# A change to a kernel

A Trainium2 kernel in raw Bass. Each change is traced through the code before it is run; then its result is given, and at the end why.

## The inputs

From the reference program:

~~~python
kernel_name = 'mk_adaln_d1_jaxref_r4_47b42b'
~~~

The reference program's inputs, by name, type and shape:

~~~text
L0_attn_input_: float32 [4, 512, 512]
L0_attn_in_proj_w: float32 [3136, 512]
L0_attn_conv1d_weight: float32 [2048, 1, 4]
L0_attn_conv1d_bias: float32 [2048]
L0_attn_z_bias: float32 [1024]
L0_attn_D: float32 [64]
L0_attn_out_proj_w: float32 [512, 1024]
L0_ffn_weight: float32 [512, 512]
L0_ffn_bias: float32 [512]
L0_c: float32 [4, 512]
L0_wmod: float32 [512, 3072]
~~~

## The kernel

This version passes the check below. Parts that the changes do not touch are left out, as marked.

~~~python
from contextlib import ExitStack
import concourse.bass as bass
from concourse import mybir
F32 = mybir.dt.float32
F32R = mybir.dt.float32r
ALU = mybir.AluOpType
ACT = mybir.ActivationFunctionType
P = 128
NB, L, D = 4, 512, 512
DI, NG, NS, NH = 1024, 8, 64, 64
HD = DI // NH
HG = NH // NG
# ... lines 13 to 20 left out
NT = 6
# ... lines 22 to 48 left out
def adaln_kernel(nc, x, w_in, conv_w, conv_b, z_bias, d_skip, w_out, w_ffn, b_ffn, cond, w_mod, out):
    with ExitStack() as ctx:
# ... lines 51 to 64 left out
        s.w_lo, s.w_place = overlaid(nc, ctx, "w_lo", [P, NT, KC, P])
# ... lines 66 to 74 left out
        s.w_hi, late = overlaid(nc, ctx, "w_hi", [P, NT, KC, P])
# ... lines 76 to 115 left out
    s.wabs, s.wdiag = s.att[:, 0, :], s.att[:, 1, :].rearrange("p (r n) -> p r n", r=4)
    s.wsta, s.wmv = sb("wsta", [P, 2, 6]), sb("wmv", [P, 2, 2])
    s.d_y = [sem(f"d_y{t}") for t in range(4)]
    s.d_x = [sem(f"d_x{t}") for t in range(4)]
    s.d_gate, s.d_bias = [sem(f"d_gate{b}") for b in range(NB)], sem("d_bias")
    s.w_abs, s.w_stats, s.w_mean, s.w_diag, s.w_step, s.w_sign, s.al_pe, s.al_done = (
        sem(n) for n in ("w_abs", "w_stats", "w_mean", "w_diag", "w_step", "w_sign", "al_pe", "al_done"))
def tile_rows(gp, t):
    if t < 2:
        return (2 * gp + t) * P
    if t < 4:
        return gp * P + (DI if t == 2 else DI + NG * NS)
    return (2 * gp + t - 4) * P + DI + 2 * NG * NS
def prologue(nc, s, x, w_in, conv_w, conv_b, z_bias, d_skip, cond, w_mod):
    with ExitStack() as ctx:
        def sb(name, shape, dt=F32):
            return ctx.enter_context(nc.sbuf_tensor("p_" + name, shape, dt))
        def sem(name):
            return ctx.enter_context(nc.semaphore("p_" + name))
        scT = sb("scT", [P, KC, NB])
        wm = sb("wm", [P, 2, KC, D])
        xt, xn = sb("xt", [P, 4, D]), sb("xn", [P, 2, D])
        st, mv, rstd = sb("st", [P, 2, 6]), sb("mv", [P, 2, 2]), sb("rstd", [P, 2, 2])
        half = sb("half", [P, 1])
        hf = sb("hf", [P, 2, L])
        stage = sb("stage", [R_ALL, 2 * HG * Q])
        lstage = sb("lstage", [R_ALL, 2 * U_TOK])
        wa_hi, wa_lo = sb("wa_hi", [P, KC, 192], F32R), sb("wa_lo", [P, KC, 192], F32R)
        wraw, wst = sb("wraw", [P, 2, D]), sb("wst", [P, 2, 2 * P])
        rows, rabs, rsg = sb("rows", [NB, 2, D]), sb("rabs", [NB, 2, D]), sb("rsg", [NB, 2, D])
        c4, th4, sc4 = rsg[:, 0, :], rabs[:, 0, :], rabs[:, 1, :]
        chunk_on = sb("chunk_on", [P, L])
        dcol = sb("dcol", [P, 1])
        R_, E_, DEN, SV, TT_, PL, DT, TMP = [sb(f"a{i}", [P, 2, L]) for i in range(8)]
        cde = sb("cde", [P, 2, NC])
        wa_raw = TMP[0:NH, 0, :]
        d_c, d_wa, d_small, d_scr, d_gate = sem("d_c"), sem("d_wa"), sem("d_small"), sem("d_scr"), sem("d_gate")
        d_x, d_wm, d_w = [sem(f"d_x{i}") for i in range(4)], [sem(f"d_wm{i}") for i in range(2)], [sem(f"d_w{i}") for i in range(2)]
        konst, kcopy = sem("konst"), sem("kcopy")
        sc_ready, sct_pe, sct_ready = sem("sc_ready"), sem("sct_pe"), sem("sct_ready")
        th_ready, mod_pe, mod_ready = sem("th_ready"), sem("mod_pe"), sem("mod_ready")
        gate_abs, gate_v, gate_ready = sem("gate_abs"), sem("gate_v"), sem("gate_ready")
        ln_bn, ln_st, ln_eps, ln_rs, ln_n = sem("ln_bn"), sem("ln_st"), sem("ln_eps"), sem("ln_rs"), sem("ln_n")
        t_pe, h_hi, h_act = sem("t_pe"), sem("h_hi"), sem("h_act")
        h_lo = [sem("h_lo_pool"), sem("h_lo_dve")]
        wa_pe, wa_act, wa_dve, gpc_half = sem("wa_pe"), sem("wa_act"), sem("wa_dve"), sem("gpc_half")
        wt_pe, w_act, w_pool = sem("wt_pe"), sem("w_act"), sem("w_pool")
        a_pe, we_pe, we_ev = sem("a_pe"), sem("we_pe"), sem("we_ev")
        a_exp, a_act, a_v, a_pool = ([sem(f"{n}{i}") for i in range(2)] for n in ("a_exp", "a_act", "a_v", "a_pool"))
        N_SMALL = 10 + 2
        A_SUM, A_END, A_LO, A_DD = 17, 18, 19, 21
        B_HI, B_EA, B_CD, B_WE, B_NEG = 1, 2, 3, 4, 5
        SEC = [1, 0, 4, 3, 2, 5]
        MOD, DTB, GATE, WB, WE = (s.bank[6], s.bank[2]), s.bank[0:2], s.bank[3:5], s.bank[5:7], (s.bank[7], s.bank[0])
        block = ctx.enter_context(nc.Block())
        @block.sync
        def _(sp):
            wmv = w_mod.rearrange("(k p) n -> p k n", p=P)
            xv = x.rearrange("b (t p) d -> (b t) p d", p=P)
            def load_x(i):
                if i >= 4:
                    sp.wait_ge(ln_n, i - 3)
                sp.dma_start(xt[:, i % 4, :], xv[i]).then_inc(d_x[i % 4], 16)
            def load_section(n):
                if n >= 2:
                    sp.wait_ge(mod_pe, n - 1)
                sp.dma_start(wm[:, n % 2, :, :], wmv[:, :, SEC[n] * D:(SEC[n] + 1) * D]).then_inc(d_wm[n % 2], 16)
            def load_weights(t):
                if t >= 2:
                    sp.wait_ge(wt_pe, 2 * (t - 2) + 2)
                sp.dma_start(wraw[:, t % 2, :], w_in[tile_rows(0, t):tile_rows(0, t) + P, :]).then_inc(d_w[t % 2], 16)
            sp.dma_start(c4, cond).then_inc(d_c, 16)
            load_section(0)
            load_x(0)
            load_x(1)
            load_section(1)
            load_x(2)
            load_x(3)
            sp.dma_start(wa_raw, w_in[2 * DI + 2 * NG * NS:, :]).then_inc(d_wa, 16)
            for i in range(4, 16):
                load_x(i)
            load_section(2)
            load_section(3)
            for t in range(NT):
                load_weights(t)
            load_section(4)
            load_section(5)
            for pb in range(2):
                rows2 = slice(pb * P, pb * P + P)
                sp.wait_ge(a_v[pb], A_DD)
                sp.dma_start(s.dd_d[rows2, :], DEN[:, pb, :]).then_inc(d_scr, 16)
                sp.wait_ge(a_v[pb], A_LO)
                sp.dma_start(s.a_d[0, rows2, :], E_[:, pb, :]).then_inc(d_scr, 16)
                sp.dma_start(s.a_d[1, rows2, :], SV[:, pb, :]).then_inc(d_scr, 16)
                sp.wait_ge(a_act[pb], B_NEG)
                sp.dma_start(s.na_d[0, rows2, :], R_[:, pb, :]).then_inc(d_scr, 16)
                sp.wait_ge(a_pool[pb], 1)
                sp.dma_start(s.na_d[1, rows2, :], PL[:, pb, :]).then_inc(d_scr, 16)
                sp.dma_start(s.ea_d[rows2, :], TT_[:, pb, :]).then_inc(d_scr, 16)
                for q in range(2):
                    b = 2 * pb + q
                    with nc.allow_non_contiguous_dma(reason="a few decays per head"):
                        sp.dma_start(s.cd_d[:, b * NC:(b + 1) * NC], cde[64 * q:64 * q + 64, pb, :]).then_inc(d_scr, 16)
            sp.wait_ge(gate_ready, 2)
            sp.dma_start(s.g_d.rearrange("g b d -> b g d"), rows[:, :, :]).then_inc(d_gate, 16)
            sp.wait_ge(d_scr, 16 * 16)
            sp.wait_ge(d_gate, 16)
        @block.gpsimd
        def _(pool):
            pool.memset(half[:, :], -0.5).then_inc(konst, 1)
            pool.wait_ge(konst, 1)
            pool.memset(s.ident[:, :], 0.0).then_inc(konst, 1)
            pool.wait_ge(konst, 2)
            pool.affine_select(out=s.ident[:, :], in_=s.ident[:, :], compare_op=ALU.not_equal, fill=1.0,
                               base=0, pattern=[[-1, P]], channel_multiplier=1).then_inc(konst, 1)
            pool.wait_ge(konst, 3)
            pool.memset(wa_hi[:, :, :].bitcast(F32), 0.0).then_inc(konst, 1)
            pool.wait_ge(konst, 4)
            pool.memset(wa_lo[:, :, :].bitcast(F32), 0.0).then_inc(konst, 1)
            def low_part(n):
                b, k = n // KC, n % KC
                pool.wait_ge(h_act, n + 1)
                pool.tensor_tensor(s.h_lo[:, b, k, :], hf[:, n % 2, :], s.h_hi[:, b, k, :].bitcast(F32),
                                   ALU.subtract).then_inc(h_lo[0], 1)
            def decay_constants():
                pool.memset(stage[:, :], 0.0).then_inc(konst, 1)
                pool.wait_ge(konst, 6)
                pool.memset(lstage[0:64, :], 0.0).then_inc(konst, 1)
                pool.wait_ge(konst, 7)
                pool.memset(lstage[64:R_ALL, :], 1.0).then_inc(konst, 1)
                pool.wait_ge(konst, 8)
                pool.memset(chunk_on[:, :], 1.0).then_inc(konst, 1)
                mrow = stage[0:64, :].rearrange("p (h s) -> p h s", s=Q)
                pool.wait_ge(konst, 9)
                pool.affine_select(out=mrow, in_=mrow, compare_op=ALU.is_ge, fill=-BIG,
                                   base=0, pattern=[[0, 2 * HG], [1, Q]], channel_multiplier=-1).then_inc(konst, 1)
                lrow = lstage[0:64, :].rearrange("p (r z) -> p r z", z=Q)
                pool.wait_ge(konst, 10)
                pool.affine_select(out=lrow, in_=lrow, compare_op=ALU.not_equal, fill=1.0,
                                   base=0, pattern=[[0, 4], [-1, Q]], channel_multiplier=1).then_inc(konst, 1)
                drow = stage[64:80, :].rearrange("p (q h s) -> p q h s", q=2, h=HG)
                pool.wait_ge(konst, 11)
                pool.affine_select(out=drow, in_=drow, compare_op=ALU.not_equal, fill=1.0,
                                   base=0, pattern=[[0, 2], [-1, HG], [0, Q]], channel_multiplier=1).then_inc(konst, 1)
                pool.wait_ge(konst, 12)
                pool.affine_select(out=drow, in_=drow, compare_op=ALU.not_equal, fill=1.0,
                                   base=-HG, pattern=[[0, 2], [-1, HG], [0, Q]], channel_multiplier=1).then_inc(konst, 1)
                ones = lstage[64:R_ALL, :].rearrange("p (q c z) -> p q c z", q=2, c=2)
                even, odd = ones[:, :, 0, :], ones[:, :, 1, :]
                pool.wait_ge(konst, 13)
                pool.affine_select(out=even, in_=even, compare_op=ALU.is_ge, fill=0.0,
                                   base=17, pattern=[[0, 2], [0, Q]], channel_multiplier=-1).then_inc(konst, 1)
                pool.wait_ge(konst, 14)
                pool.affine_select(out=odd, in_=odd, compare_op=ALU.is_ge, fill=0.0,
                                   base=-18, pattern=[[0, 2], [0, Q]], channel_multiplier=1).then_inc(konst, 1)
                cmv = chunk_on[:, :].rearrange("p (c q) -> p c q", q=Q)
                pool.wait_ge(konst, 15)
                pool.affine_select(out=cmv, in_=cmv, compare_op=ALU.not_equal, fill=0.0,
                                   base=0, pattern=[[0, NC], [1, Q]], channel_multiplier=0).then_inc(konst, 1)
            for i in range(16 + 5):
                if i < 16:
                    pool.wait_ge(ln_st, i + 1)
                    if i >= 2:
                        pool.wait_ge(ln_n, i - 1)
                    pool.tensor_scalar(rstd[:, i % 2, 0:1], mv[:, i % 2, 1:2], EPS, None, ALU.add).then_inc(ln_eps, 1)
                    pool.wait_ge(ln_eps, i + 1)
                    pool.tensor_tensor(rstd[:, i % 2, 1:2], rstd[:, i % 2, 0:1], half[:, :], ALU.pow).then_inc(ln_rs, 1)
                if i >= 5 and i % 2 == 1:
                    low_part(i - 5)
            pool.wait_ge(konst, 5)
# ... lines 286 to 290 left out
            def weights(n):
                t, w = n // 2, slice(2 * (n % 2), 2 * (n % 2) + 2)
                pool.wait_ge(w_act, n + 1)
                pool.tensor_tensor(s.w_lo[:, t, w, :], wst[:, n % 2, :].rearrange("p (k r) -> p k r", k=2),
                                   s.w_hi[:, t, w, :].bitcast(F32), ALU.subtract).then_inc(w_pool, 1)
            for pb in range(2):
                for n in range(NT * pb, NT * pb + NT):
                    weights(n)
# ... lines 299 to 416 left out
                link(pb, dve.reciprocal(den, dt))
                linked(pb)
                link(pb, dve.tensor_scalar(den, den, dcol[:, 0:1], None, ALU.mult))
                assert done[pb] == A_DD
            modulation(2)
            modulation(3)
            dve.wait_ge(gate_abs, 2)
            for n in range(2):
                dve.tensor_scalar(rsg[:, n, :], GATE[n][0:NB, :], 0.0, 2.0, ALU.is_ge, ALU.mult).then_inc(gate_v, 1)
            dve.wait_ge(gate_v, 2)
            dve.tensor_scalar(rsg[:, :, :], rsg[:, :, :], -1.0, None, ALU.add).then_inc(gate_v, 1)
            dve.tensor_scalar(rabs[:, :, :], rabs[:, :, :], 0.25, None, ALU.max).then_inc(gate_v, 1)
            dve.wait_ge(gate_v, 4)
            for n in range(2):
                dve.tensor_tensor(rows[:, n, :], rsg[:, n, :], rabs[:, n, :], ALU.mult).then_inc(gate_ready, 1)
        @block.scalar
        def _(act):
            cwv = conv_w.rearrange("(g p) o k -> p g (o k)", p=P)
            cbv = conv_b.rearrange("(g p o) -> p g o", p=P, o=1)
            zbv = z_bias.rearrange("(g p o) -> p g o", p=P, o=1)
            dv = d_skip.rearrange("(h o) -> h o", o=1)
            act.wait_ge(d_c, 16)
            act.activation(th4, c4, ACT.Tanh, scale=0.5).then_inc(th_ready, 1)
            with nc.allow_non_contiguous_dma(reason="small vectors laid out by partition"):
                for t in range(4):
                    n = slice(t, 8, 2) if t < 2 else slice(4 * t, 4 * t + 4)
                    o = t * (KS + 1)
                    act.dma_start(s.gpc[:, :, o:o + KS], cwv[:, n, :]).then_inc(d_small, 16)
                    act.dma_start(s.gpc[:, :, o + KS:o + KS + 1], cbv[:, n, :]).then_inc(d_small, 16)
                for t in range(2):
                    act.dma_start(s.gpc[:, :, 20 + t:21 + t], zbv[:, t:8:2, :]).then_inc(d_small, 16)
                act.dma_start(dcol[0:64, :], dv).then_inc(d_small, 16)
                act.dma_start(dcol[64:128, :], dv).then_inc(d_small, 16)
            act.wait_ge(konst, 5)
            act.wait_ge(wa_pe, 1)
            act.activation(wa_hi[:, :, 64:128], s.bank[5][:, 0:KC * NH].rearrange("p (k h) -> p k h", k=KC),
                           ACT.Copy).then_inc(wa_act, 1)
            act.wait_ge(mod_ready, 2)
            def make_h(n):
                b, k = n // KC, n % KC
                act.wait_ge(t_pe, 4 * b + 4)
                scale, bias = s.mod_t[:, 0, k, b:b + 1], s.mod_t[:, 1, k, b:b + 1]
                act.activation(s.h_hi[:, b, k, :], s.bank[4 * (b % 2) + k][:, :], ACT.Identity, scale=scale, bias=bias).then_inc(h_hi, 1)
                if n >= 2:
                    act.wait_ge(h_lo[n % 2], n // 2)
                act.activation(hf[:, n % 2, :], s.bank[4 * (b % 2) + k][:, :], ACT.Identity, scale=scale, bias=bias).then_inc(h_act, 1)
            def softplus_inputs(pb):
                act.wait_ge(a_v[pb], 1)
                act.activation(E_[:, pb, :], DTB[pb][:, :], ACT.Abs).then_inc(a_exp[pb], 1)
                act.wait_ge(a_exp[pb], 1)
                act.activation(E_[:, pb, :], E_[:, pb, :], ACT.Exp, scale=-1.0).then_inc(a_exp[pb], 1)
            def decays(pb):
                act.wait_ge(a_v[pb], A_SUM)
                act.activation(E_[:, pb, :].bitcast(F32R), PL[:, pb, :], ACT.Copy).then_inc(a_act[pb], 1)
                act.activation(TT_[:, pb, :], PL[:, pb, :], ACT.Exp).then_inc(a_act[pb], 1)
                act.activation(cde[:, pb, :], PL[:, pb, :].rearrange("p (c q) -> p c q", q=Q)[:, :, Q - 1], ACT.Exp)\
                   .then_inc(a_act[pb], 1)
                act.wait_ge(a_v[pb], A_END)
                act.activation(TMP[:, pb, :], TMP[:, pb, :], ACT.Exp).then_inc(a_act[pb], 1)
                act.wait_ge(a_act[pb], B_HI)
                act.activation(R_[:, pb, :], E_[:, pb, :], ACT.Copy, scale=-1.0).then_inc(a_act[pb], 1)
            def end_decays(pb):
                act.wait_ge(we_pe, pb + 1)
                for i in range(UPS):
                    act.activation(s.wend[:, :, 2 * pb:2 * pb + 2, i, :],
                                   WE[pb][:, i * P:(i + 1) * P].rearrange("p (q g h) -> p g q h", q=2, g=GP),
                                   ACT.Copy).then_inc(we_ev, 1)
            def weights(n):
                t, hh = n // 2, n % 2
                act.wait_ge(wt_pe, n + 1)
                act.activation(s.w_hi[:, t, 2 * hh:2 * hh + 2, :],
                               WB[hh][:, 0:2 * P].rearrange("p (k r) -> p k r", k=2), ACT.Copy)
                if n >= 2:
                    act.wait_ge(w_pool, n - 1)
                act.activation(wst[:, hh, :], WB[hh][:, 0:2 * P], ACT.Copy).then_inc(w_act, 1)
            for n in range(16):
                make_h(n)
            softplus_inputs(0)
            softplus_inputs(1)
            act.wait_ge(konst, 16)
# ... lines 497 to 506 stand in the diff
                act.wait_ge(mod_pe, 5 + n)
                act.activation(rabs[:, n, :], GATE[n][0:NB, :], ACT.Abs).then_inc(gate_abs, 1)
        @block.tensor
        def _(pe):
            pe.wait_ge(sc_ready, 1)
            pe.wait_ge(konst, 3)
            for k in range(KC):
                ins = pe.transpose(s.bank[4][:, k * NB:(k + 1) * NB], sc4[:, k * P:(k + 1) * P], s.ident[0:NB, 0:NB])
            ins.then_inc(sct_pe, 1)
            def section(n):
                pe.wait_ge(d_wm[n % 2], 16 * (n // 2 + 1))
                if n >= 2:
                    pe.wait_ge(mod_ready, 2)
                for m in range(KC):
                    for k in range(KC):
                        ins = pe.matmul(MOD[n // 2][:, (n * KC + m) * NB:(n * KC + m + 1) * NB],
                                        wm[:, n % 2, k, m * P:(m + 1) * P], scT[:, k, :],
                                        start=(k == 0), stop=(k == KC - 1))
                ins.then_inc(mod_pe, 1)
            def turn(i):
                b = i // 4
                pe.wait_ge(ln_n, i + 1)
                if i == 4:
                    pe.wait_ge(mod_ready, 2)
                    pe.wait_ge(wa_dve, 1)
                if b >= 2 and i % 4 == 0:
                    pe.wait_ge(h_act, 4 * (b - 1))
                for k in range(KC):
                    ins = pe.transpose(s.bank[4 * (b % 2) + k][:, (i % 4) * P:(i % 4 + 1) * P], xn[:, i % 2, k * P:(k + 1) * P],
                                       s.ident[:, :])
                ins.then_inc(t_pe, 1)
            def dt_inputs(pb):
                pe.wait_ge(wa_dve, 1)
                for i in range(2):
                    pe.wait_ge(h_lo[i], 4 * pb + 4)
                n = 0
                for q in range(2):
                    b, w = 2 * pb + q, slice(64 - 64 * q, 192 - 64 * q)
                    for k in range(KC):
                        for wt, h in ((wa_hi, s.h_hi), (wa_hi, s.h_lo), (wa_lo, s.h_hi)):
                            ins = pe.matmul(DTB[pb][:, :], wt[:, k, w], h[:, b, k, :],
                                            start=(n == 0), stop=(n == 23))
                            n += 1
                ins.then_inc(a_pe, 1)
            def end_decays(pb):
                pe.wait_ge(a_act[pb], B_WE)
                for i in range(UPS):
                    ins = pe.transpose(WE[pb][:, i * P:(i + 1) * P], TMP[:, pb, i * P:(i + 1) * P], s.ident[:, :])
                ins.then_inc(we_pe, 1)
            pe.wait_ge(sct_ready, 1)
            section(0)
            section(1)
            pe.wait_ge(d_wa, 16)
            for k in range(KC):
                ins = pe.transpose(s.bank[5][:, k * NH:(k + 1) * NH], wa_raw[:, k * P:(k + 1) * P],
                                   s.ident[0:NH, 0:NH])
            ins.then_inc(wa_pe, 1)
            for i in range(4):
                turn(i)
            for i in range(4, 16):
                turn(i)
            pe.wait_ge(h_act, 12)
            dt_inputs(0)
            dt_inputs(1)
# ... lines 571 to 577 stand in the diff
                    pe.wait_ge(w_act, n - 1)
                for k in range(2):
# ... lines 580 to 591 stand in the diff
    pre = [(0, 0), (0, 1), (0, 2), (0, 3)]
    places = [(1, 0), (1, 1), (1, 2)]
    for n in range(STEPS - 1):
        places += [(n + 1, 3), (n, 5), (n + 2, 0), (n, 4), (n + 2, 1), (n + 2, 2)]
    places += [(STEPS - 1, 5), (STEPS - 1, 4)]
    order, at, end = list(pre), {}, {}
    for p, (n, t) in enumerate(places):
        if n >= STEPS:
            continue
        for part in range(2):
            half = 2 * p + part
            slot = 4 * (half // 3) + 1 + half % 3
            at[slot] = (len(order), part)
        end[len(order)] = slot
        order.append((n, t))
    return order, at, end
TILES, PART_AT, TILE_END = tile_order()
TILE_NO = {nt: k for k, nt in enumerate(TILES)}
CONVS = [sum(t < 4 for _, t in TILES[:k]) for k in range(len(TILES) + 1)]
CONV_LAG = {0: 1, 1: 2, 2: 1, 3: 2}
TANH_LAG = {0: 3, 1: 4, 2: 3, 3: 4, 4: 2, 5: 2}
SILU_LAG = {0: 4, 1: 4, 2: 4, 3: 5, 4: 2, 5: 3}
def due(slot, lag):
    return [k for k, end in TILE_END.items() if TILES[k][1] in lag and end + lag[TILES[k][1]] == slot + 8]
W_ORDER = [0, 1, 2, 3, 5, 4]
W_AT = {16 + 15: 0, 32: 1, 35: 2, 36: 3, 39: 4, 40: 5, 43: 6, 44: 7, 59: 8, 60: 9, 63: 10, 64: 11}
NWP, NWO, NWF = 12 * (GP - 1), 16, 8
OUT_UNIT = 50
def piece_at(slot):
    gp, r = slot // 64, slot % 64
    if r == 0 and gp > 0:
        return (gp - 1) * 12 + 11
    if r in W_AT and gp < GP - 1:
        return gp * 12 + W_AT[r]
    j = (slot - 4 * OUT_UNIT - 3) // 4 * 2 + (slot % 4 == 0)
    if slot >= 4 * OUT_UNIT + 3 and slot % 4 in (3, 0) and j < NWO + NWF:
        return NWP + j
    return None
TAIL_AT = {246: (0, 0), 247: (0, 1), 249: (0, 2), 250: (0, 3), 251: (1, 0), 253: (1, 1), 254: (1, 2), 255: (1, 3)}
def main_part(nc, s, outer, x, w_in, w_out, w_ffn, b_ffn):
    with ExitStack() as ctx:
        def sb(name, shape, dt=F32):
            return ctx.enter_context(nc.sbuf_tensor("m_" + name, shape, dt))
        def sem(name):
            return outer.enter_context(nc.semaphore("m_" + name))
        m_ = Shared()
        xs, Bt = sb("xs", [P, 2, 2, L]), sb("Bt", [P, 2, L])
        Ct = sb("Ct", [P, 2, 2, L])
        cv = sb("cv", [P, 3, L])
        wraw = sb("wraw", [P, 2, D])
        wst = sb("wst", [P, 2, 2 * P])
        cd = sb("cd", [P, GP, HG, NB * NC])
        ea, dd = sb("ea", [P, 2, 2, L]), sb("dd", [P, 2, L])
        gate = sb("gate", [P, 2, L])
        M = sb("M", [P, 2, 2, HG * Q])
        Xp = sb("Xp", [P, 2, 2 * HG, 32])
        Xw = sb("Xw", [P, 2, HG * HD])
        BTs = sb("BTs", [P, P])
        S, S1 = sb("S", [P, 4, HG * HD]), sb("S1", [P, 2, HG * HD])
        y1 = sb("y1", [P, 2, 2, L])
        t1 = sb("t1", [P, 2, L])
        A, DB, XT, GB, YS = s.bank[0:3], s.bank[3], s.bank[4], s.bank[5], s.pair
        cd_ready, zeroed = sem("cd_ready"), sem("zeroed")
        rl_ready, ea_ready, wraw_ready = ([sem(f"{n}{i}") for i in range(2)] for n in ("rl_ready", "ea_ready", "wraw_ready"))
        dd_ready = sem("dd_ready")
        in_done, lin_done, tap_done, conv_done, tanh_done, silu_done = (
            sem(n) for n in ("in_done", "lin_done", "tap_done", "conv_done", "tanh_done", "silu_done"))
        d_done, exp_done, xt_done, xp_done, xw_done, bt_done, bt_read, g_done, m_done = (
            sem(n) for n in ("d_done", "exp_done", "xt_done", "xp_done", "xw_done", "bt_done", "bt_read", "g_done", "m_done"))
        yd_done, st_done, yo_done, s_part, s_new, yo_scaled, y1_done = (
            sem(n) for n in ("yd_done", "st_done", "yo_done", "s_part", "s_new", "yo_scaled", "y1_done"))
        t1_done, t2_done, y_out, y_stored = (sem(n) for n in ("t1_done", "t2_done", "y_out", "y_stored"))
        w_pe, w_copied, w_lo_done = sem("w_pe"), sem("w_copied"), sem("w_lo_done")
        ones_ready = sem("ones_ready")
        LAST = STEPS - 1
        NP = NWP + NWO + NWF
        m_.in_done, m_.silu_done, m_.exp_done, m_.m_done, m_.yd_done, m_.xt_done, m_.t1_done = (
            in_done, silu_done, exp_done, m_done, yd_done, xt_done, t1_done)
        m_.g_done, m_.yo_done, m_.y_out, m_.y_stored, m_.w_lo_done, m_.w_copied, m_.d_done = (
            g_done, yo_done, y_out, y_stored, w_lo_done, w_copied, d_done)
# ... lines 672 to 691 left out
        def sync(sp, tail):
# ... lines 693 to 720 left out
            def load_weights(gp, i):
                t = W_ORDER[i]
                src = w_x[gp, t] if t < 2 else w_bc[t - 2, gp] if t < 4 else w_z[gp, t - 4]
                if gp > 1 or i >= 2:
                    sp.wait_ge(w_pe, (gp - 1) * 12 + 2 * (i - 2) + 2)
                sp.dma_start(wraw[:, i % 2, :], src).then_inc(wraw_ready[i % 2], 16)
# ... lines 727 to 741 left out
            for v in range(-2, NU):
# ... lines 743 to 753 left out
                if v >= 0 and n // NB < GP - 1:
                    gp, b = n // NB, n % NB
                    if (b, i) == (0, 3):
                        load_weights(gp + 1, 0)
                        load_weights(gp + 1, 1)
                    if (b, i) in ((2, 0), (2, 1), (2, 2), (2, 3)):
                        load_weights(gp + 1, i + 2)
# ... lines 761 to 782 left out
        def tensor(pe, tail):
# ... lines 784 to 856 left out
            def weights(i):
                raw, half = i // 2, i % 2
                if half == 0:
                    pe.wait_ge(wraw_ready[raw % 2], 16 * (raw // 2 + 1))
                    if i >= NWP + NWO:
                        pe.wait_ge(s.w_sign, (i - NWP - NWO) // 2 + 1)
                wait(pe, w_copied, i)
                for k in range(2):
                    ins = pe.transpose(XT[:, k * P:(k + 1) * P], wraw[:, raw % 2, (2 * half + k) * P:(2 * half + k + 1) * P],
                                       s.ident[:, :])
                ins.then_inc(w_pe, 1)
# ... lines 868 to 877 left out
            for v in range(-2, NU):
                u = v + 2
                for sl in range(4):
# ... lines 881 to 902 left out
                    if v >= 0 and piece_at(slot) is not None:
                        if sl == 3:
                            pe.wait_ge(xp_done, u + 1)
                        weights(piece_at(slot))
# ... lines 907 to 910 left out
        def scalar(act, tail):
# ... lines 912 to 938 left out
            def weights(i):
                half = i % 2
                turned = XT[:, 0:256].rearrange("p (k r) -> p k r", k=2)
                act.wait_ge(w_pe, i + 1)
                if i >= NWP + NWO:
                    act.wait_ge(in_done, TILE_NO[LAST - 1, 4] + 1)
                    act.activation(s.sign[:, 2 * half:2 * half + 2, rows_of(i)], turned, ACT.Copy).then_inc(w_copied, 1)
                    return
                wait(act, w_lo_done, i - 1)
                act.activation(high_of(i), turned, ACT.Copy)
                act.activation(wst[:, half, :], XT[:, 0:256], ACT.Copy).then_inc(w_copied, 1)
# ... lines 950 to 962 left out
            for v in range(-2, NU):
                u = v + 2
                for sl in range(4):
                    slot = 4 * v + sl
                    if slot >= 1 and piece_at(slot - 1) is not None:
                        weights(piece_at(slot - 1))
                    for k in due(slot, {t: 1 for t in range(NT)}):
# ... lines 970 to 1432 left out
~~~

## The check

Each version is built for the chip and then run in the instruction-level simulator with its race detector on. The run must end, and the outputs must be finite and agree with the reference within bounds. A version can fail by a data race, a semaphore race, a deadlock, NaN or inf, wrong values, a read of memory that it has not written, or a refusal by the build. The simulator fills memory that was never written with NaN and refuses most reads of bytes that still belong to an earlier tile.

## Change 1, to the kernel above

~~~diff
--- before.py
+++ after.py
@@ -497,10 +497,12 @@
             for i in range(2):
                 act.activation(s.R[:, i, :, :].rearrange("p q n -> p (q n)"), stage[:, :], ACT.Copy).then_inc(kcopy, 1)
                 act.activation(s.Lm[:, i, :, :].rearrange("p q n -> p (q n)"), lstage[:, :], ACT.Copy).then_inc(kcopy, 1)
-            for n in range(2 * NT):
+            for n in range(4):
                 weights(n)
             decays(0)
             decays(1)
+            for n in range(4, 2 * NT):
+                weights(n)
             end_decays(0)
             end_decays(1)
             for n in range(2):
@@ -571,7 +573,7 @@
             section(2)
             section(3)
             pe.wait_ge(h_act, 16)
-            for n in range(2 * NT):
+            def weights(n):
                 t, hh = n // 2, n % 2
                 pe.wait_ge(d_w[t % 2], 16 * (t // 2 + 1))
                 if n >= 2:
@@ -580,12 +582,16 @@
                     ins = pe.transpose(WB[hh][:, k * P:(k + 1) * P],
                                        wraw[:, t % 2, (2 * hh + k) * P:(2 * hh + k + 1) * P], s.ident[:, :])
                 ins.then_inc(wt_pe, 1)
+            for n in range(4):
+                weights(n)
             for n in range(2):
                 pe.wait_ge(d_wm[n], 48)
                 for k in range(KC):
                     ins = pe.matmul(GATE[n][0:NB, :], scT[:, k, :], wm[:, n, k, :],
                                     start=(k == 0), stop=(k == KC - 1))
                 ins.then_inc(mod_pe, 1)
+            for n in range(4, 2 * NT):
+                weights(n)
             for pb in range(2):
                 end_decays(pb)
 def tile_order():
~~~

### Trace

1. The diff, hunk by hunk.
- Scalar prologue: `weights(n)` for 0..11 is split into 0..3 before `decays(0)`, `decays(1)`, and 4..11 after them. It touches `s.w_hi`, `wst`, `WB` (banks 5, 6), `wt_pe`, `w_pool`, `w_act`.
- Tensor prologue, first part: the loop body becomes `def weights(n)`, with the same waits on `d_w`.
- Tensor prologue, second part: `weights` 0..3 run, then the two `GATE` matmul groups (banks 3, 4, waits on `d_wm`), then `weights` 4..11, then `end_decays`.

2. The function itself. In `weights(n)`, `t, hh = n // 2, n % 2`, so n=0..3 reads `wraw` slots 0, 0, 1, 1 and waits `d_w[0]` 16, 16, then `d_w[1]` 16, 16. For n=2 the wait is `w_act` 1, for n=3 it is 2. Across both loops n still runs 0..11 once each, so `wt_pe` would end at 12 as before. Nothing is lost in the definition.

3. Scalar's first four pieces. n=0 waits `wt_pe` 1 and raises `w_act` to 1; n=3 waits `wt_pe` 4 and `w_pool` 2, raising `w_act` to 4. The pool's `weights(0)` and `weights(1)` supply `w_pool` 2 after `w_act` 1 and 2. Some pool lines just before that loop are left out, but this part keeps its order from the passing version. Tensor's n=3 needs only `w_act` 2, so it can complete.

4. Do the moved gate matmuls have their operand? They wait `pe.wait_ge(d_wm[n], 48)`. Each `load_section` adds 16 to `d_wm[n % 2]`: sections 0, 2, 4 bring `d_wm[0]` to 16, 32, 48, and sections 1, 3, 5 do this for `d_wm[1]`. Reaching 48 on `d_wm[0]` therefore requires `load_section(4)` to have been issued and landed. The Trainium skill's DMA page says that the full increment means the data has landed, and that a semaphore wait for a DMA happens on the issuing sequencer before dispatch.

5. When does the sync queue issue `load_section(4)`? The printed order is `load_section(2)`, `load_section(3)`, `for t in range(NT): load_weights(t)`, `load_section(4)`, `load_section(5)`. With `NT = 6`, the guard `sp.wait_ge(wt_pe, 2 * (t - 2) + 2)` gives:
- t=0, 1: no wait.
- t=2: `wt_pe` 2.
- t=3: `wt_pe` 4.
- t=4: `wt_pe` 6.
- t=5: `wt_pe` 8.
Only then comes `load_section(4)`, with its own wait `mod_pe` 3, which `section(2)` meets.

6. How far is `wt_pe` when tensor reaches the gate wait? Only `weights` increments it, once per call, and calls 0..3 precede the wait: the value is 4. Sync passes t=3 and stops at t=4, needing 6. The fifth and sixth increments come from `weights(4)` and `weights(5)`, now behind the gate matmuls in tensor's stream. The gate wait needs `d_wm[0]` at 48, whose last 16 sits behind sync's stop. At that point `d_wm[0]` is 32. Each side waits for the other.

7. Could anything else release it? In the old order all 12 calls preceded the gate wait, so `wt_pe` could reach 8 and sync could proceed. The diff has no hunk in the sync block. `d_wm` is a prologue semaphore, raised in the printed code only by `load_section`; `wt_pe` is raised only by `weights`. The left-out pool and vector lines are unchanged, and an extra increment of 16 there would not fit the exact 16 per section count that sections 0..3 and the gates use.

8. Might another failure come earlier? Tensor's four transposes write `WB` banks 5 and 6 after `h_act` 16, as before. The gate matmuls never start, so banks 3 and 4 gain no new access. Scalar goes on to `decays(0)` and `decays(1)` sooner than before: they read `PL`, write `E_`, `TT_`, `cde`, `TMP` and `R_`, and keep their waits on `a_v` 17 and 18 and on `a_act`. These buffers are not shared with `wst` or `WB`. The moved scalar pieces 4..11 then stop at `wt_pe` 5, which never arrives.

9. Weighing. The cycle tensor (`d_wm[0]` 48) → sync (`wt_pe` 6) → tensor holds on every schedule, independent of timing. No printed line shows an earlier race or a new illegal operand. The forecast is a hang in the prologue.

Verdict before the run: it deadlocks (chance of passing: 2 in 100).

### Result

The version deadlocked.

~~~text
DeadlockException: Deadlock detected!
simulate(): machine quiescent with 63 timeline(s) still parked — deadlock:
  core 0 I-276: parked on SemWait { wait: SyncWait { sync_type: semaphore, id: 139, ant_name: Some("p_w_act"), wait_mode: sem_ge_imm, wait_value: Some(5), wait_reg: None }, receive_overhead_ns: 35 }
  core 0 I-555: parked on SemWait { wait: SyncWait { sync_type: semaphore, id: 121, ant_name: Some("p_gate_abs"), wait_mode: sem_ge_imm, wait_value: Some(2), wait_reg: None }, receive_overhead_ns: 7 }
[cut]
~~~

## Trying a fix

Step 6 found it. `p_w_act` at 5 is the pool's `weights(4)`, starved by scalar; `p_gate_abs` at 2 is the vector engine's wait. The message is cut before the cycle. `load_section(4)` and `load_section(5)` must precede `load_weights(4)`, so that the early gate matmuls keep their place.

~~~diff
--- before.py
+++ after.py
@@ -197,8 +197,10 @@
             load_section(2)
             load_section(3)
-            for t in range(NT):
+            for t in range(4):
                 load_weights(t)
             load_section(4)
             load_section(5)
+            for t in range(4, NT):
+                load_weights(t)
             for pb in range(2):
                 rows2 = slice(pb * P, pb * P + P)
~~~

Loads 0 to 3 need at most `wt_pe` 4, and the two sections need `mod_pe` 3 and 4, all raised before the gate wait. Both `d_wm` then reach 48, and `wt_pe` can go on to 6 and 8. Each slot of `wm` is still guarded by `mod_pe`. The remaining risk is that left-out vector or pool lines tie `decays(1)` to later pieces, which is unlikely because their buffers are split by `pb`. Chance of passing: 85 in 100.

The patched version passed the check.

The run confirms that the two section loads can be issued after four weight loads, and that no later wait closes a cycle; it was a simulator run, not one on a chip. The patch cures the fault and keeps both halves of the change. Weight loads 4 and 5 now queue behind the sections' `mod_pe` waits. By the printed waits, issuing both sections directly after `load_section(3)` would also break the cycle; that order was not run. The forecast's "unlikely" about left-out vector and pool lines was a guess.

## Why change 1 failed

In-order queues whose semaphore waits form a cycle hang on every schedule; the rule comes from the code. Before the change all 12 pieces stood ahead of the gate wait in the tensor queue, so the weight loads never depended on the gates. A chip would hang too, though this was not run; the Trainium skill's page on hangs names unsatisfiable waits as a cause.

The trace in hindsight. The verdict before the run was right. Step 6 decided it, on the counts set down in steps 4 and 5, and these steps hold. Step 3 leaned on left-out pool lines and step 7 on left-out pool and vector lines; the message agrees with step 3, since the pool is parked at `w_act` 5, which means the first four pieces went through on scalar. Step 8 miscounts: the four calls of tensor's `weights` make eight transposes, two for each call, and `decays` reads `E_` and `TMP` as well as `PL`; neither slip touches the verdict. The result also fits step 8's claim about scalar's later pieces. Whether scalar was parked at `wt_pe` 5 itself is likely, but not in the uncut lines. The patched version passed with only the sync queue's order altered, which bears out the cycle.

To carry over. When work on one engine is moved behind a wait on a DMA, walk the issuing queue in order up to that DMA and compare every wait passed on the way with the semaphore count reached before the moved work.
